# A change to a kernel

A Trainium2 kernel in raw Bass. Each change is traced through the code before it is run; then its result is given, and at the end why.

## The inputs

The reference program's inputs, by name, type and shape:

~~~text
x: float32 [4, 256, 256]
ctx_2048: float32 [4, 256, 256]
L0_xattn_Wq: float32 [256, 256]
L0_xattn_bq: float32 [256]
L0_xattn_Wk: float32 [256, 256]
L0_xattn_bk: float32 [256]
L0_xattn_Wv: float32 [256, 256]
L0_xattn_bv: float32 [256]
L0_xattn_Wo: float32 [256, 256]
L0_xattn_bo: float32 [256]
L0_ffn_positions: int32 [2, 128]
L0_ffn_ln1_w: float32 [256]
L0_ffn_ln2_w: float32 [256]
L0_ffn_q_w: float32 [3072, 256]
L0_ffn_kv_w: float32 [4160, 256]
L0_ffn_o_w: float32 [256, 2048]
L0_ffn_gate_w: float32 [16, 256]
L0_ffn_w1: float32 [16, 352, 256]
L0_ffn_w2: float32 [16, 256, 176]
L0_ffn_sh_gu_w: float32 [704, 256]
L0_ffn_sh_down_w: float32 [256, 352]
L1_xattn_Wq: float32 [256, 256]
L1_xattn_bq: float32 [256]
L1_xattn_Wkv: float32 [256, 512]
L1_xattn_bkv: float32 [512]
L1_xattn_Wp: float32 [256, 256]
L1_xattn_bp: float32 [256]
L1_ffn_gate_weight: float32 [32, 256]
L1_ffn_gate_up_proj: float32 [32, 192, 256]
L1_ffn_down_proj: float32 [32, 256, 96]
~~~

## The kernel

This version passes the check below. Parts that the changes do not touch are left out, as marked.

~~~python
from contextlib import ExitStack
import numpy as np
import concourse.bass as bass
from concourse import mybir
from concourse.alu_op_type import AluOpType as ALU
F32 = mybir.dt.float32
F32R = mybir.dt.float32r
BF16 = mybir.dt.bfloat16
I16 = mybir.dt.int16
ACT = mybir.ActivationFunctionType
AX = mybir.AxisListType
P = 128
B, S, D = 4, 256, 256
T = B * S
NT = T // P
NC = D // P
H, HD = 16, 16
HALF = 512
NHALF = T // HALF
class Counter:
    def __init__(self, sem):
        self.engine, self.sem, self.n = None, sem, 0
# ... lines 23 to 25 left out
    def after(self, instruction):
        self.n += 1
        instruction.then_inc(self.sem, 1)
        self.engine.wait_ge(self.sem, self.n)
class Core:
    def __init__(self, nc, ctx, dram):
        self.nc, self.ctx, self.dram = nc, ctx, dram
# ... lines 33 to 35 left out
    def sb(self, name, shape, dtype=F32, ctx=None):
        return (ctx or self.ctx).enter_context(self.nc.sbuf_tensor(name, shape, dtype))
    def ps(self, name, shape, dtype=F32, ctx=None):
        return (ctx or self.ctx).enter_context(self.nc.psum_tensor(name, shape, dtype))
    def sem(self, name):
        return self.ctx.enter_context(self.nc.semaphore(name))
# ... lines 42 to 45 left out
        self.stages[stage] = (sems, runs + 1)
        return sems, runs
    def column(self, tensor, t):
# ... lines 49 to 55 stand in the diff
    with nc.Block() as block:
        @block.sync
        def _(sp):
# ... lines 59 to 64 stand in the diff
            dve.wait_ge(loaded, 48)
            nc.vector.tensor_copy(c.ident_bf[:], c.ident[:]).then_inc(prepared, 1)
            nc.vector.memset(c.ones[:], 1.0).then_inc(prepared, 1)
            dve.wait_ge(prepared, 2)
def row_statistics(c, src, eps=1e-5, second_eps=None, meanwhile=None):
    nc = c.nc
    before = c.roots
    with nc.Block() as block:
        if meanwhile:
            block.sync(meanwhile)
        @block.vector
        def _(dve):
            step = c.steps.on(dve)
            for t in range(NT):
                ins = nc.vector.bn_stats(c.bn[:, t, :], src[:, t, :])
            step.after(ins)
            for t in range(NT):
                ins = nc.vector.bn_aggr(c.mean_var[:, t, :], c.bn[:, t, :])
            step.after(ins)
            step.after(nc.vector.tensor_scalar(c.stat[:, 0, :], c.mean_var[:, :, 1], eps, None, ALU.add))
            inverse_root(c, dve, step, c.stat[:, 0, :], c.rstd[:])
            step.after(nc.vector.scalar_tensor_tensor(out=c.shift[:], in0=c.mean_var[:, :, 0], scalar=-1.0,
                                                      in1=c.rstd[:], op0=ALU.mult, op1=ALU.mult))
            if second_eps is not None:
                step.after(nc.vector.tensor_tensor(c.stat[:, 0, :], c.mean_var[:, :, 1], c.rstd[:], ALU.mult))
                step.after(nc.vector.tensor_tensor(c.stat[:, 0, :], c.stat[:, 0, :], c.rstd[:], ALU.mult))
                step.after(nc.vector.tensor_scalar(c.stat[:, 0, :], c.stat[:, 0, :], second_eps, None, ALU.add))
                inverse_root(c, dve, step, c.stat[:, 0, :], c.rms[:])
                nc.vector.tensor_tensor(c.scale2[:], c.rstd[:], c.rms[:], ALU.mult)
                step.after(nc.vector.tensor_tensor(c.shift2[:], c.shift[:], c.rms[:], ALU.mult))
        @block.scalar
        def _(act):
            for n in range(1 if second_eps is None else 2):
                act.wait_ge(c.root_asked, before + n + 1)
                nc.scalar.activation(c.stat[:, 1, :], c.stat[:, 0, :], ACT.Sqrt).then_inc(c.root_done, 1)
def inverse_root(c, dve, step, value, out):
# ... lines 101 to 107 left out
    step.after(nc.vector.tensor_tensor(u, r, r, ALU.mult))
    step.after(nc.vector.tensor_tensor(u, u, value, ALU.mult))
    step.after(nc.vector.tensor_scalar(u, u, -0.5, 1.5, ALU.mult, ALU.add))
    step.after(nc.vector.tensor_tensor(out, r, u, ALU.mult))
POOL_HEADS = 11
FIRST_HEADS = 5
def head_attention(c):
    nc = c.nc
    with ExitStack() as ctx:
        w = c.sb("ha_w", [P, NC, 4 * D], ctx=ctx)
        bias = c.sb("ha_bias", [1, 4 * D], ctx=ctx)
        w1 = c.sb("ha_w1", [P, NC, 2 * D], ctx=ctx)
        bias_k1 = c.sb("ha_bias_k1", [1, D], ctx=ctx)
# ... lines 121 to 126 stand in the diff
        ex = [c.sb(f"ha_ex{k}", [P, H, H], ctx=ctx) for k in range(2)]
        at = [c.sb(f"ha_at{k}", [P, H, HD], ctx=ctx) for k in range(2)]
        qk_prod = c.sb("ha_qk_prod", [P, H, H * HD], ctx=ctx)
# ... lines 130 to 135 stand in the diff
        psKV = c.ps("ha_psKV", [P, 2 * D], ctx=ctx)
        ps1 = c.ps("ha_ps1", [P, 2 * D], ctx=ctx)
        psA = c.ps("ha_psA", [P, NC * P], ctx=ctx)
# ... lines 139 to 144 stand in the diff
        qkv_done = c.sem("ha_qkv_done")
        kv1_done = c.sem("ha_kv1_done")
# ... lines 147 to 162 left out
        OWN = 4
        AHEAD = 3
# ... lines 165 to 173 stand in the diff
                for j in range(2):
                    body(i * 2 + (1 + j), (1 + j) % 2)
            for t in range(NT - AHEAD, NT):
                body(t, t % 2)
        def tokens(t):
            return slice(t * P, (t + 1) * P) if isinstance(t, int) else bass.ds(t * P, P)
        def exists(t, ahead):
            return not isinstance(t, int) or t + ahead < NT
        def wait(engine, sem, count):
            if not (isinstance(count, int) and count <= 0):
                engine.wait_ge(sem, count)
        with nc.Block() as block:
# ... lines 186 to 193 stand in the diff
                def norm(t, k):
                    nc.scalar.activation(xn[k][:], c.x[:, t, :], ACT.Identity, scale=c.column(c.rstd, t),
                                         bias=c.column(c.shift, t)).then_inc(normed, 1)
                def take_xT(t, k):
                    act.wait_ge(x_turned, t + 1)
                    nc.scalar.activation(xT[k][:].rearrange("p c t -> p (c t)"), psT[:],
                                         ACT.Copy).then_inc(xT_ready, 1)
                def take_qk(t, k):
                    act.wait_ge(qkv_done, t + 1)
                    nc.scalar.activation(q[k][:].rearrange("p h d -> p (h d)"), psQ[:], ACT.Copy)
                    nc.scalar.activation(kk[k][:].rearrange("p h d -> p (h d)"), psKV[:, 0:D],
                                         ACT.Copy).then_inc(qk_ready, 1)
                def take_v(t, k):
                    wait(act, pv_pool, t - 1)
                    wait(act, pv_dve, t - 1)
                    nc.scalar.activation(vT[k][:].rearrange("p d g -> p g d"),
                                         psKV[:, D:2 * D].rearrange("p (g d) -> p g d", g=H),
                                         ACT.Copy).then_inc(v_ready, 1)
                def take_kv1(t):
                    act.wait_ge(kv1_done, t + 1)
                    nc.scalar.activation(c.kf[:, t, :], ps1[:, 0:D], ACT.Copy)
                    for n in range(NC):
                        ins = nc.scalar.activation(c.vf[:, n, tokens(t)], ps1[:, D + n * P:D + (n + 1) * P],
                                                   ACT.Identity, bias=c.vecs[:, 4 + n:5 + n])
                    ins.then_inc(kv1_ready, 1)
                def exponential(t, k):
                    act.wait_ge(sub_done, t + 1)
                    wait(act, pv_pool, t - 1)
                    nc.scalar.activation(ex[k][:], sc[:], ACT.Exp).then_inc(exp_done, 1)
                def body(t, k):
                    if exists(t, 2):
                        take_qk(t + 2, k)
                    if exists(t, 3):
# ... lines 227 to 233 stand in the diff
                        exponential(t + 1, 1 - k)
                    act.wait_ge(at_turned, t + 1)
                    nc.scalar.activation(aT[:].rearrange("p c t -> p (c t)"), psA[:],
                                         ACT.Copy).then_inc(aT_ready, 1)
                norm(0, 0)
# ... lines 239 to 251 stand in the diff
            @block.tensor
            def _(pe):
                def front(t, k):
# ... lines 255 to 260 left out
                    pe.wait_ge(ctx_loaded[k], loads_of_slot(t, k))
                    wait(pe, v_ready, t)
                    nc.tensor.matmul(psQ[:], c.ones[0:1, 0:P], bias[:, 0:D], start=True, stop=False)
                    for n in range(NC):
                        nc.tensor.matmul(psQ[:], xT[k][:, n, :], w[:, n, 0:D], start=False, stop=(n == NC - 1))
                    nc.tensor.matmul(psKV[:], c.ones[0:1, 0:P], bias[:, D:3 * D], start=True, stop=False)
                    for n in range(NC):
# ... lines 268 to 286 stand in the diff
                    for n in range(NC):
                        ins = nc.tensor.transpose(psA[:, n * P:(n + 1) * P],
                                                  at[k][:, 8 * n:8 * n + 8, :].rearrange("p h d -> p (h d)"),
                                                  c.ident[:])
# ... lines 291 to 293 left out
                    nc.tensor.matmul(psO[:], c.ones[0:1, 0:P], bias[:, 3 * D:4 * D], start=True, stop=False)
# ... lines 295 to 302 left out
            def qk_products(engine, h0, h1, k):
                n = h1 - h0
                return engine.tensor_tensor(qk_prod[:, h0:h1, :].rearrange("p h (g d) -> p h g d", d=HD),
                                            q[k][:, h0:h1, :].unsqueeze(2).to_broadcast([P, n, H, HD]),
                                            kk[k][:].unsqueeze(1).to_broadcast([P, n, H, HD]), ALU.mult)
            def pv_products(engine, h0, h1, k):
                n = h1 - h0
                return engine.tensor_tensor(pv_prod[:, h0:h1, :].rearrange("p h (d g) -> p h d g", g=H),
                                            ex[k][:, h0:h1, :].unsqueeze(2).to_broadcast([P, n, HD, H]),
                                            vT[k][:].unsqueeze(1).to_broadcast([P, n, HD, H]), ALU.mult)
            @block.gpsimd
            def _(pool):
                def qk(t, k):
                    pool.wait_ge(qk_ready, t + 1)
                    wait(pool, scored, t)
                    heads = FIRST_HEADS if isinstance(t, int) and t == 0 else POOL_HEADS
# ... lines 319 to 329 left out
            def _(dve):
# ... lines 331 to 348 left out
                def normalise(t, k):
# ... lines 350 to 354 left out
                    nc.vector.tensor_tensor(ex[k][:], ex[k][:], red[:].unsqueeze(2).to_broadcast([P, H, H]),
                                            ALU.mult).then_inc(prob_ready, 1)
# ... lines 357 to 380 left out
def causal_block(c):
    nc = c.nc
    tile_step = c.sem("cb_tile_step")
    def keep_normed(pool, t):
        nc.gpsimd.tensor_scalar(c.hid[:, t, :], c.x[:, t, :], c.column(c.rstd, t), c.column(c.shift, t),
                                ALU.mult, ALU.add).then_inc(tile_step, 1)
    with ExitStack() as ctx:
        weights = CausalWeights(c, ctx)
        row_statistics(c, c.x, second_eps=1e-6, meanwhile=weights.load_first)
# ... lines 390 to 402 left out
def loads_of_slot(t, k):
    return ((t - k) // 2 + 1) * 16 if isinstance(t, int) else (t - k) * 8 + 16
def norm_to_feature_major(c, name, src, scale, shift, gain=None, tile_work=None):
    nc = c.nc
    with ExitStack() as ctx:
        z = c.sb(name + "_z", [P, NT, D], ctx=ctx)
        groups = [(half, n) for half in range(NHALF) for n in range(NC)]
# ... lines 410 to 414 left out
        def part(x, half, n):
            return c.fT[x][:, n, half * HALF:(half + 1) * HALF]
        with nc.Block() as block:
# ... lines 418 to 428 left out
            def _(pe):
                for g, (half, n) in enumerate(groups):
                    if n == 0:
                        pe.wait_ge(normed_act, half_tiles + (half + 1) * per_half // 2)
                        pe.wait_ge(normed_dve, half_tiles + (half + 1) * per_half // 2)
# ... lines 434 to 438 left out
            def _(dve):
                for t in range(1, NT, 2):
                    nc.vector.tensor_scalar(z[:, t, :], src[:, t, :], scale[:, t:t + 1],
                                            0.0 if shift is None else shift[:, t:t + 1],
                                            ALU.mult, ALU.add).then_inc(normed_dve, 1)
# ... lines 444 to 491 left out
class CausalWeights:
# ... lines 493 to 499 left out
    def load_qkv(self, sp, p):
        sp.dma_start(self.raw[:], self.c.dram["ca_w"][p]).then_inc(self.qkv_loaded, 16)
    def load_wo(self, sp, p):
        sp.dma_start(self.raw_o[:], self.c.dram["ca_wo"][p]).then_inc(self.wo_loaded, 16)
    def load_first(self, sp):
        self.load_qkv(sp, 0)
        self.load_wo(sp, 0)
        sp.dma_start(self.mask_raw[:], self.c.dram["mask"]).then_inc(self.mask_loaded, 16)
def causal_attention(c, weights):
    nc = c.nc
    with ExitStack() as ctx:
# ... lines 511 to 521 left out
        dummy = c.sb("ca_dummy", [P, 1], ctx=ctx)
# ... lines 523 to 527 left out
        mask_ready, zeroed = c.sem("ca_mask_ready"), c.sem("ca_zeroed")
# ... lines 529 to 532 left out
        s_done = c.sem("ca_s_done")
# ... lines 534 to 546 left out
        def projected(j, x):
            if j < 8:
                m, h, half = j // 4, j // 2 % 2, j % 2
# ... lines 550 to 560 left out
        with nc.Block() as block:
# ... lines 562 to 569 left out
            def _(pool):
# ... lines 571 to 579 left out
                def body(p, first, last):
                    for u in range(8):
# ... lines 582 to 585 left out
                        nc.gpsimd.tensor_tensor(e[k][:, P:], e[k][:, P:], inv[:, k, 1:2].to_broadcast([P, 2 * P]),
                                                ALU.mult).then_inc(p_done, 1)
# ... lines 588 to 593 left out
            def _(act):
                nc.scalar.activation(dummy[:], c.ones[:, 0:1], ACT.Exp)
                def split(part, p):
                    if part == 3:
                        act.wait_ge(weights.wo_loaded, p * 16 + 16)
                        wait(act, out_done, p * 4)
                        nc.scalar.activation(wo[0][:], raw_o[:], ACT.Copy).then_inc(w_hi, 1)
                    else:
                        act.wait_ge(weights.qkv_loaded, p * 16 + 16)
                        wait(act, proj_done, p * 12)
                        nc.scalar.activation(w[0][:, part], raw[:, part], ACT.Copy).then_inc(w_hi, 1)
                def evacuate(p, j):
                    act.wait_ge(proj_done, p * 12 + (j + 1))
                    dst, scale = projected(j, 0)
                    nc.scalar.activation(dst, bank_view(j), ACT.Copy, scale=scale).then_inc(proj_hi, 1)
# ... lines 609 to 612 left out
                def body(p, first, last):
                    for s in range(12):
# ... lines 615 to 621 left out
                        if s >= 5 and s % 2 == 1:
# ... lines 623 to 626 left out
                            nc.scalar.activation(oT[0][:, :, b * S:(b + 1) * S], ps_o[:], ACT.Copy).then_inc(oT_hi, 1)
                        if 2 <= s < 10:
                            k = s % 2
                            act.wait_ge(t_done, p * 8 + (s - 1))
                            nc.scalar.activation(pT[k][0][:], ps_t[:], ACT.Copy).then_inc(pT_hi, 1)
# ... lines 632 to 649 left out
            def _(pe):
                def project(p, j):
# ... lines 652 to 656 left out
                    if j < 8:
                        h, half = j // 2 % 2, j % 2
# ... lines 659 to 672 left out
                def scores(p, u):
# ... lines 674 to 683 left out
                    ins.then_inc(s_done, 1)
# ... lines 685 to 702 left out
                def output(j):
                    ch, half = j // 2, j % 2
# ... lines 705 to 753 left out
            def _(dve):
                nc.vector.memset(c.out_t[:], 0.0).then_inc(zeroed, 1)
                dve.wait_ge(weights.mask_loaded, 16)
                nc.vector.tensor_copy(mask[:], mask_raw[:]).then_inc(mask_ready, 1)
                dve.wait_ge(zeroed, 1)
# ... lines 759 to 768 left out
                def add(p, j):
                    ch, half = j // 2, j % 2
# ... lines 771 to 776 left out
                def body(p, first, last):
                    for s in range(12):
# ... lines 779 to 791 left out
                        if s < 8:
                            k, e_s = s % 4, ps_s[s % 2]
                            dve.wait_ge(s_done, p * 8 + (s + 1))
# ... lines 795 to 824 left out
def route(c, name, n_experts, top_k, expert_weights, threshold=None, shared=False):
    nc = c.nc
    width = n_experts + 8
    with ExitStack() as ctx:
# ... lines 829 to 847 left out
        def spread(col, n):
            return col.unsqueeze(2).to_broadcast([P, NT, n])
        with nc.Block() as block:
# ... lines 851 to 854 left out
            def _(act):
                act.wait_ge(expert_weights.gate_loaded, 16)
                nc.scalar.activation(g[0][:], gate[:], ACT.Copy).then_inc(g_hi, 1)
                for k in range(NHALF):
                    act.wait_ge(logits, k + 1)
                    nc.scalar.activation(by_expert[:, k * HALF:(k + 1) * HALF], ps_e[k][:],
                                         ACT.Copy).then_inc(logits_out, 1)
                expert_weights.split_hi(act, 0, 0)
                act.wait_ge(shifted, 1)
                nc.scalar.activation(experts, experts, ACT.Exp).then_inc(exped, 1)
                for k in range(NHALF):
                    act.wait_ge(turned, k + 1)
                    nc.scalar.activation(c.route_t[0:ROWS, k * HALF:(k + 1) * HALF], ps_w[k][:],
                                         ACT.Copy).then_inc(hi_done, 1)
# ... lines 869 to 891 left out
            def _(dve):
# ... lines 893 to 902 left out
                nc.vector.tensor_tensor(experts, ps_l[:], spread(red[:], n_experts), ALU.subtract).then_inc(shifted, 1)
# ... lines 904 to 930 left out
                nc.vector.tensor_tensor(weights[:, :, 0:n_experts], experts, spread(red[:], n_experts),
                                        ALU.mult).then_inc(weighted, 1)
# ... lines 933 to 937 left out
class ExpertWeights:
# ... lines 939 to 947 left out
    def load_first(self, sp):
        sp.dma_start(self.gate[:], self.c.dram[self.name + "_gate"]).then_inc(self.gate_loaded, 16)
        self.load(sp, 0, 0)
        self.load(sp, 1, 1)
    def load(self, sp, ck, k):
        if not (isinstance(ck, int) and ck < 2):
            sp.wait_ge(self.w_lo, ck - 1)
        sp.dma_start(self.raw[k][:], self.c.dram[self.name + "_w"][ck]).then_inc(self.loaded[k], 16)
    def split_hi(self, act, ck, k):
        act.wait_ge(self.loaded[k], loads_of_slot(ck, k))
        if not (isinstance(ck, int) and ck < 2):
            act.wait_ge(self.down_done, ck * 2 - 2)
        self.c.nc.scalar.activation(self.w[k][0][:], self.raw[k][:], ACT.Copy).then_inc(self.w_hi, 1)
# ... lines 961 to 964 left out
def experts(c, name, n_chunks, weights):
    nc = c.nc
    with ExitStack() as ctx:
# ... lines 968 to 977 left out
        zeroed = c.sem(name + "_zeroed")
# ... lines 979 to 994 left out
        with nc.Block() as block:
# ... lines 996 to 1002 left out
            def _(act):
                def take_hi(n, h):
                    act.wait_ge(inner_done, n + 1)
                    nc.scalar.activation(a[h][0][:], inner[h][:], ACT.Copy).then_inc(a_hi, 1)
# ... lines 1007 to 1018 left out
                for ch in range(NC):
                    for h in range(NHALF):
                        nc.scalar.activation(c.out_t[:, ch, h * HALF:(h + 1) * HALF], acc[ch][h][:],
                                             ACT.Copy).then_inc(taken, 1)
            @block.tensor
            def _(pe):
# ... lines 1025 to 1052 left out
                pe.wait_ge(zeroed, 1)
# ... lines 1054 to 1060 left out
            def _(dve):
                nc.vector.memset(zeros[:], 0.0).then_inc(zeroed, 1)
# ... lines 1063 to 1065 left out
                def body(ck, k):
                    for h in range(2):
# ... lines 1068 to 1074 left out
                        nc.vector.tensor_tensor(routed[h][:], ps_r[:], gated[h][:], ALU.mult).then_inc(routed_done, 1)
# ... lines 1076 to 1079 left out
                        nc.vector.tensor_tensor(inner[h][:], ps_u[:], routed[h][:], ALU.mult).then_inc(inner_done, 1)
                in_pairs(dve, n_chunks, body)
                take_lo(2 * n_chunks - 1, 1)
def routed_block(c):
    nc = c.nc
    before = c.roots
    with ExitStack() as ctx:
        weights = ExpertWeights(c, ctx, "rb_moe", 16)
        sq = c.sb("rb_sq", [P, NT, D], ctx=ctx)
        with nc.Block() as block:
# ... lines 1090 to 1093 left out
            def _(dve):
# ... lines 1095 to 1097 left out
                step.after(nc.vector.tensor_scalar(c.stat[:, 0, :], c.stat[:, 0, :], 1.0 / D, 1e-6, ALU.mult, ALU.add))
# ... lines 1099 to 1107 left out
SLOT = 4 * HD
LN255 = float(np.log(255.0))
NPAIR = H // 2
class Operands:
    pass
def quantised_attention(c):
    with ExitStack() as ctx:
# ... lines 1115 to 1118 left out
        def load_weights(sp):
            sp.dma_start(a.w_raw[:], c.dram["qa_w"]).then_inc(a.loaded, 16)
            sp.dma_start(a.bias_q[:], c.dram["qa_bias_q"]).then_inc(a.loaded, 16)
        row_statistics(c, c.x, meanwhile=load_weights)
# ... lines 1123 to 1125 left out
        a.q_parts = c.sb("qa_q_parts", [P, NPAIR, T], BF16, ctx=ctx)
# ... lines 1127 to 1134 left out
def quantise(c, a):
    nc = c.nc
    with ExitStack() as ctx:
        w_raw = a.w_raw
        wq = [c.sb(f"qa_wq{x}", [P, NC, D], F32R, ctx=ctx) for x in range(2)]
        q_rows = c.sb("qa_q_rows", [P, NT, H, 4, HD], BF16, ctx=ctx)
        k_rows = c.sb("qa_k_rows", [P, NT, H, 4, HD], BF16, ctx=ctx)
# ... lines 1142 to 1147 stand in the diff
        sk = c.sb("qa_sk", [P, NT * H], ctx=ctx)
        inv = c.sb("qa_inv_scale", [P, NT * H], ctx=ctx)
# ... lines 1150 to 1153 left out
        q_done = c.sem("qa_q_done")
        rest_ready = c.sem("qa_rest_ready")
# ... lines 1156 to 1162 stand in the diff
        groups = [("v", n) for n in range(NC)] + [("k", n) for n in range(NPAIR)] + [("q", n) for n in range(NPAIR)]
        dve_groups = [g for g, (kind, n) in enumerate(groups) if kind == "q" and n % 4]
        act_groups = [g for g in range(len(groups)) if g not in dve_groups]
        def source(kind, n, t):
            if kind == "v":
                return v_cols[:, n, t * P:(t + 1) * P]
            rows = q_rows if kind == "q" else k_rows
            return rows[:, t, 2 * n:2 * n + 2].rearrange("p h s d -> p (h s d)")
        def target(kind, n):
            if kind == "v":
                return a.v_int[:, :, n * P:(n + 1) * P]
            return (a.q_parts if kind == "q" else a.k_parts)[:, n, :].rearrange("p (t n) -> p t n", t=NT)
        def slot(g):
            return slots[g % 4][:].rearrange("p (t n) -> p t n", t=NT)
        def rows(tensor, part):
            return tensor[:, :, :, part, :].rearrange("p t h d -> p (t h) d")
# ... lines 1179 to 1187 stand in the diff
            @block.scalar
            def _(act):
                def evacuate(g):
                    act.wait_ge(turned, g + 1)
                    nc.scalar.activation(target(*groups[g]), slot(g), ACT.Copy).then_inc(by_act, 1)
                act.wait_ge(a.loaded, 32)
                nc.scalar.activation(wq[0][:], w_raw[:, :, 0:D], ACT.Copy).then_inc(w_hi, 1)
                nc.scalar.activation(a.wp[0][:], w_raw[:, :, D:], ACT.Copy).then_inc(w_hi, 1)
                act.wait_ge(rest_ready, 1)
                nc.scalar.activation(rows(k_rows, 0), rest[:], ACT.Copy).then_inc(part_done, 1)
                act.wait_ge(inv_v_ready, 1)
                for ch in range(NC):
                    nc.scalar.activation(v_ints[:, ch, :], c.vf[:, ch, :], ACT.Copy,
                                         scale=inv_v[:, ch:ch + 1]).then_inc(v_rounded, 1)
                for part in (1, 2):
# ... lines 1203 to 1212 stand in the diff
                pe.wait_ge(w_lo, 1)
                for t in range(NT):
# ... lines 1215 to 1221 left out
                for g, (kind, n) in enumerate(groups):
# ... lines 1223 to 1227 left out
                    if n == 0:
                        if kind == "v":
                            pe.wait_ge(v_ready, NC)
                        elif kind == "k":
                            pe.wait_ge(zeroed, 1)
# ... lines 1233 to 1239 stand in the diff
                    ins.then_inc(turned, 1)
            @block.vector
            def _(dve):
                step = c.steps.on(dve)
                def spread(col):
                    return col.unsqueeze(2).to_broadcast([P, NT * H, HD])
                def integers(out, values, scale, factor):
                    step.after(nc.vector.tensor_reduce(scale, values, AX.X, ALU.max, apply_absolute_value=True))
                    step.after(nc.vector.tensor_scalar(scale, scale, factor / 127.0, 1e-8, ALU.mult, ALU.max))
                    step.after(nc.vector.reciprocal(inv[:], scale))
                    if factor != 1.0:
# ... lines 1251 to 1258 stand in the diff
                for j in range(4):
                    dve.wait_ge(q_done, j + 1)
# ... lines 1261 to 1265 left out
                nc.vector.tensor_tensor(rest[:], rest[:], rows(k_rows, 0), ALU.subtract).then_inc(rest_ready, 1)
                for ch in range(NC):
                    dve.wait_ge(v_rounded, ch + 1)
                    nc.vector.tensor_scalar(v_cols[:, ch, :], v_ints[:, ch, :], 127.0, -127.0, ALU.min,
                                            ALU.max).then_inc(v_ready, 1)
# ... lines 1271 to 1277 stand in the diff
def attend(c, a):
    nc = c.nc
    LAG_T, LAG_V = 2, 3
    with ExitStack() as ctx:
        q_now = c.sb("qa_q_now", [P, NPAIR, P], BF16, ctx=ctx)
# ... lines 1283 to 1288 left out
        at = c.sb("qa_at", [P, H, HD], ctx=ctx)
        dummy = c.sb("qa_dummy", [P, 1], ctx=ctx)
        ps_s = [c.ps(f"qa_s{k}", [P, T], ctx=ctx) for k in range(2)]
        ps_t = [c.ps(f"qa_t{k}", [P, T], BF16, ctx=ctx) for k in range(2)]
# ... lines 1293 to 1298 stand in the diff
        exp_done = c.sem("qa_exp_done")
        t_done = c.sem("qa_t_done")
# ... lines 1301 to 1310 left out
        def tokens(t):
            return slice(t * P, (t + 1) * P) if isinstance(t, int) else bass.ds(t * P, P)
        with nc.Block() as block:
# ... lines 1314 to 1322 stand in the diff
            @block.tensor
            def _(pe):
                def scores(t, h):
                    pe.wait_ge(exp_done, t * H + h + 1)
                    r0 = (h % 2) * SLOT
                    for half in range(2):
                        ins = nc.tensor.matmul(ps_s[h % 2][:, half * HALF:(half + 1) * HALF],
                                               q_now[r0:r0 + 3 * HD, h // 2, :],
                                               a.k_parts[r0:r0 + 3 * HD, h // 2, half * HALF:(half + 1) * HALF],
                                               start=True, stop=True)
                    ins.then_inc(s_done, 1)
# ... lines 1334 to 1339 left out
                def weigh(t, h):
# ... lines 1341 to 1343 left out
                    for n in range(NT):
                        ins = nc.tensor.matmul(ps_o[:, h, :], pT[h % 2][:, n * P:(n + 1) * P],
                                               a.v_int[:, n, h * HD:(h + 1) * HD], start=(n == 0), stop=(n == NT - 1))
# ... lines 1347 to 1355 left out
                def lagging(t, s, lag, work):
                    if s >= lag:
                        work(t, s - lag)
                    elif not (isinstance(t, int) and t == 0):
                        work(t - 1, H + s - lag)
# ... lines 1361 to 1367 stand in the diff
                        if h == 5 and not first:
                            turn_output(t - 1)
# ... lines 1370 to 1376 left out
            def _(dve):
# ... lines 1378 to 1380 left out
                def finish(t):
                    dve.wait_ge(inv_done, t + 1)
                    dve.wait_ge(pv_done, t + 1)
                    nc.vector.tensor_tensor(at[:], ps_o[:], inv[:].unsqueeze(2).to_broadcast([P, H, HD]),
                                            ALU.mult).then_inc(at_done, 1)
                def split_lo(t):
                    dve.wait_ge(a_hi, t + 1)
                    for ch in range(NC):
                        ins = nc.vector.scalar_tensor_tensor(out=a.aT[1][:, ch, tokens(t)], in0=ps_a[:, ch, :],
                                                             scalar=a.sv[:, ch:ch + 1],
                                                             in1=f32(a.aT[0][:, ch, tokens(t)]), op0=ALU.mult,
# ... lines 1392 to 1396 left out
                def body(t, first):
                    for h in range(H):
                        if h == 3 and not first:
                            finish(t - 1)
                        dve.wait_ge(s_done, t * H + (h + 1))
# ... lines 1402 to 1404 left out
                        nc.vector.tensor_scalar(shift[:, h % 4:h % 4 + 1], top[:, h % 4:h % 4 + 1],
                                                a.sq[:, t, h:h + 1], LN255, ALU.mult, ALU.add).then_inc(shift_done, 1)
                        if not (first and h < 2) and h % 2 == 0:
# ... lines 1408 to 1410 left out
                                take(t - 1, H - 2)
                        if h == 2 and not first:
# ... lines 1413 to 1418 stand in the diff
                finish(NT - 1)
                split_lo(NT - 1)
            @block.scalar
            def _(act):
                nc.scalar.activation(dummy[:], c.ones[:, 0:1], ACT.Exp).then_inc(exp_done, 2)
                def take(t, h):
                    act.wait_ge(t_done, t * H + (h + 1))
                    nc.scalar.activation(pT[h % 2][:], ps_t[h % 2][:].bitcast(I16), ACT.Copy).then_inc(out_act, 1)
                def split_hi(t):
                    act.wait_ge(a_turned, t + 1)
                    for ch in range(NC):
                        ins = nc.scalar.activation(a.aT[0][:, ch, tokens(t)], ps_a[:, ch, :], ACT.Copy,
                                                   scale=a.sv[:, ch:ch + 1])
                    ins.then_inc(a_hi, 1)
                def body(t, first):
                    for h in range(H):
                        if h % 2 == 1:
                            if h >= 2:
                                take(t, h - 2)
                            elif not first:
                                take(t - 1, H - 1)
                        act.wait_ge(shift_done, t * H + (h + 1))
                        nc.scalar.activation(e[h % 4][:], ps_s[h % 2][:], ACT.Exp, bias=shift[:, h % 4:h % 4 + 1],
                                             scale=a.sq[:, t, h:h + 1],
                                             accum_out=total[:, t, h:h + 1]).then_inc(exp_done, 1)
                        if h == 6 and not first:
# ... lines 1445 to 1448 left out
def project_out(c, a):
    nc = c.nc
    with ExitStack() as ctx:
        bank = [c.ps(f"qa_out{k}", [P, HALF], ctx=ctx) for k in range(4)]
        done, out = c.sem("qa_out_done"), c.sem("qa_out_out")
        with nc.Block() as block:
            @block.tensor
            def _(pe):
                for j in range(4):
                    out_ch, half = j // 2, j % 2
                    for n, (x, y) in enumerate(PASSES):
                        for ch in range(NC):
                            ins = nc.tensor.matmul(bank[j][:], a.wp[x][:, ch, out_ch * P:(out_ch + 1) * P],
                                                   a.aT[y][:, ch, half * HALF:(half + 1) * HALF],
# ... lines 1463 to 1465 left out
            def _(act):
                for j in range(4):
                    out_ch, half = j // 2, j % 2
                    act.wait_ge(done, j + 1)
                    nc.scalar.activation(c.out_t[:, out_ch, half * HALF:(half + 1) * HALF], bank[j][:],
# ... lines 1471 to 1473 left out
def threshold_block(c):
    with ExitStack() as ctx:
        weights = ExpertWeights(c, ctx, "tb_moe", 32)
        row_statistics(c, c.x, meanwhile=weights.load_first)
# ... lines 1478 to 1481 left out
def build(nc, dram, out):
    with ExitStack() as ctx:
        c = Core(nc, ctx, dram)
# ... lines 1485 to 1487 left out
        c.ones = c.sb("ones", [P, P])
# ... lines 1489 to 1498 left out
        c.kf = c.sb("kf", [P, NT, D])
        c.vf = c.sb("vf", [P, NC, T])
# ... lines 1501 to 1507 stand in the diff
        quantised_attention(c)
        threshold_block(c)
# ... lines 1510 to 1518 left out
def chunks(gate, up, down, sizes, n_chunks):
    rows = n_chunks * P
    pad = lambda m: np.concatenate([m, np.zeros((rows - len(m), D), np.float32)])
    turned = lambda m: pad(m).reshape(n_chunks, P, NC, P).transpose(0, 3, 2, 1).reshape(n_chunks, P, NC * P)
    of_row = np.repeat(np.arange(len(sizes)), sizes)
    select = np.zeros((P, rows), np.float32)
    for part in range(2):
        select[ROWS * part + of_row, np.arange(len(of_row))] = 1.0
    select = select.reshape(P, n_chunks, P).transpose(1, 0, 2)
    return np.concatenate([turned(gate), turned(up), pad(down).reshape(n_chunks, P, D), select], axis=2)
def arrays_of(inputs):
# ... lines 1530 to 1533 left out
    out["ctx_tiles"] = ctx_t.reshape(NT, P, NC, P).transpose(0, 3, 2, 1)
# ... lines 1535 to 1553 left out
    w1, w2, sh = a["L0_ffn_w1"], a["L0_ffn_w2"], a["L0_ffn_sh_gu_w"]
# ... lines 1555 to 1564 left out
def kernel(**inputs):
# ... lines 1566 to 1569 left out
    dram = {n: nc.dram_tensor("in_" + n, v.shape, mybir.dt.from_np(v.dtype), kind="ExternalInput").ap()
# ... lines 1571 to 1576 left out
~~~

## The check

Each version is built for the chip and then run in the instruction-level simulator with its race detector on. The run must end, and the outputs must be finite and agree with the reference within bounds. A version can fail by a data race, a semaphore race, a deadlock, NaN or inf, wrong values, a read of memory that it has not written, or a refusal by the build. The simulator fills memory that was never written with NaN and refuses most reads of bytes that still belong to an earlier tile.

## Change 1, to the kernel above

~~~diff
--- before.py
+++ after.py
@@ -49,7 +49,7 @@
         return tensor[:, t:t + 1] if isinstance(t, int) else tensor[:, bass.ds(t, 1)]
 def f32(ap):
     return ap.bitcast(F32)
-def load_constants(c):
+def load_constants(c, load_weights):
     nc = c.nc
     loaded = c.sem("const_loaded")
     prepared = c.sem("const_prepared")
@@ -59,6 +59,7 @@
             sp.dma_start(c.x[:], c.dram["x"]).then_inc(loaded, 16)
             sp.dma_start(c.ident[:], c.dram["ident"]).then_inc(loaded, 16)
             sp.dma_start(c.vecs[:], c.dram["vecs"]).then_inc(loaded, 16)
+            load_weights(sp)
             sp.wait_ge(loaded, 48)
         @block.vector
         def _(dve):
@@ -121,6 +122,7 @@
         xn = [c.sb(f"ha_xn{k}", [P, D], ctx=ctx) for k in range(2)]
         xT = [c.sb(f"ha_xT{k}", [P, NC, P], ctx=ctx) for k in range(2)]
         cT = [c.sb(f"ha_cT{k}", [P, NC, P], ctx=ctx) for k in range(2)]
+        cT1 = [c.sb(f"ha_cT1{k}", [P, NC, P], ctx=ctx) for k in range(2)]
         q = [c.sb(f"ha_q{k}", [P, H, HD], ctx=ctx) for k in range(2)]
         kk = [c.sb(f"ha_k{k}", [P, H, HD], ctx=ctx) for k in range(2)]
         vT = [c.sb(f"ha_v{k}", [P, HD, H], ctx=ctx) for k in range(2)]
@@ -130,6 +132,7 @@
         pv_prod = c.sb("ha_pv_prod", [P, H, HD * H], ctx=ctx)
         sc = c.sb("ha_sc", [P, H, H], ctx=ctx)
         red = c.sb("ha_red", [P, H], ctx=ctx)
+        dummy = c.sb("ha_dummy", [P, 1], ctx=ctx)
         aT = c.sb("ha_aT", [P, NC, P], ctx=ctx)
         psT = c.ps("ha_psT", [P, NC * P], ctx=ctx)
         psQ = c.ps("ha_psQ", [P, D], ctx=ctx)
@@ -139,6 +142,7 @@
         psO = c.ps("ha_psO", [P, D], ctx=ctx)
         w_loaded, w1_loaded = c.sem("ha_w_loaded"), c.sem("ha_w1_loaded")
         ctx_loaded = [c.sem(f"ha_ctx_loaded{k}") for k in range(2)]
+        ctx1_loaded = [c.sem(f"ha_ctx1_loaded{k}") for k in range(2)]
         normed = c.sem("ha_normed")
         x_turned = c.sem("ha_x_turned")
         xT_ready = c.sem("ha_xT_ready")
@@ -165,9 +169,12 @@
         def load_weights(sp):
             sp.dma_start(w[:], c.dram["ha_w"]).then_inc(w_loaded, 16)
             sp.dma_start(bias[:], c.dram["ha_bias"]).then_inc(w_loaded, 16)
+            for k in range(2):
+                sp.dma_start(cT[k][:], c.dram["ctx_tiles"][k]).then_inc(ctx_loaded[k], 16)
             sp.dma_start(w1[:], c.dram["qa_wkv"]).then_inc(w1_loaded, 16)
             sp.dma_start(bias_k1[:], c.dram["qa_bias_k"]).then_inc(w1_loaded, 16)
-        row_statistics(c, c.x, meanwhile=load_weights)
+        load_constants(c, load_weights)
+        row_statistics(c, c.x)
         def turns(engine, body):
             body(0, 0)
             with engine.Fori(0, (NT - 1 - AHEAD) // 2) as i:
@@ -186,8 +193,11 @@
             @block.sync
             def _(sp):
                 def load(t, k):
+                    if not (isinstance(t, int) and t < 2):
+                        sp.wait_ge(qkv_done, t - 1)
+                        sp.dma_start(cT[k][:], c.dram["ctx_tiles"][t]).then_inc(ctx_loaded[k], 16)
                     wait(sp, kv1_done, t - 1)
-                    sp.dma_start(cT[k][:], c.dram["ctx_tiles"][t]).then_inc(ctx_loaded[k], 16)
+                    sp.dma_start(cT1[k][:], c.dram["ctx_tiles"][t]).then_inc(ctx1_loaded[k], 16)
                 in_pairs(sp, NT, load)
             @block.scalar
             def _(act):
@@ -227,7 +237,7 @@
                         norm(t + 3, 1 - k)
                     if exists(t, 2):
                         take_v(t + 2, k)
-                        take_kv1(t + 2)
+                    take_kv1(t)
                     if exists(t, 3):
                         take_xT(t + 3, 1 - k)
                     if exists(t, 1):
@@ -239,13 +249,12 @@
                 norm(1, 1)
                 take_xT(0, 0)
                 norm(2, 0)
+                nc.scalar.activation(dummy[:], c.ones[:, 0:1], ACT.Exp)
                 take_qk(0, 0)
                 take_v(0, 0)
-                take_kv1(0)
                 take_xT(1, 1)
                 take_qk(1, 1)
                 take_v(1, 1)
-                take_kv1(1)
                 take_xT(2, 0)
                 exponential(0, 0)
                 turns(act, body)
@@ -268,19 +277,22 @@
                         ins = nc.tensor.matmul(psKV[:], cT[k][:, n, :], w[:, n, D:3 * D], start=False,
                                                stop=(n == NC - 1))
                     ins.then_inc(qkv_done, 1)
+                def project_kv1(t, k):
                     if isinstance(t, int) and t == 0:
                         pe.wait_ge(w1_loaded, 32)
+                    pe.wait_ge(ctx1_loaded[k], loads_of_slot(t, k))
                     wait(pe, kv1_ready, t)
                     nc.tensor.matmul(ps1[:, 0:D], c.ones[0:1, 0:P], bias_k1[:], start=True, stop=False)
                     for n in range(NC):
-                        nc.tensor.matmul(ps1[:, 0:D], cT[k][:, n, :], w1[:, n, 0:D], start=False, stop=(n == NC - 1))
+                        nc.tensor.matmul(ps1[:, 0:D], cT1[k][:, n, :], w1[:, n, 0:D], start=False, stop=(n == NC - 1))
                     for out in range(NC):
                         for n in range(NC):
                             ins = nc.tensor.matmul(ps1[:, D + out * P:D + (out + 1) * P],
-                                                   w1[:, n, D + out * P:D + (out + 1) * P], cT[k][:, n, :],
+                                                   w1[:, n, D + out * P:D + (out + 1) * P], cT1[k][:, n, :],
                                                    start=(n == 0), stop=(n == NC - 1))
                     ins.then_inc(kv1_done, 1)
                 def body(t, k):
+                    project_kv1(t, k)
                     if exists(t, 3):
                         front(t + 3, 1 - k)
                     pe.wait_ge(at_ready, t + 1)
@@ -1142,6 +1154,7 @@
         v_cols = c.sb("qa_v_cols", [P, NC, T], BF16, ctx=ctx)
         qf = c.sb("qa_qf", [P, NT * H, HD], ctx=ctx)
         ints = c.sb("qa_ints", [P, NT * H, HD], I16, ctx=ctx)
+        k_ints = c.sb("qa_k_ints", [P, NT * H, HD], BF16, ctx=ctx)
         q_ints = c.sb("qa_q_ints", [P, NT * H, HD], I16, ctx=ctx)
         v_ints = c.sb("qa_v_ints", [P, NC, T], I16, ctx=ctx)
         rest = c.sb("qa_rest", [P, NT * H, HD], ctx=ctx)
@@ -1156,7 +1169,7 @@
         part_done = c.sem("qa_part_done")
         inv_v_ready, v_rounded = c.sem("qa_inv_v_ready"), c.sem("qa_v_rounded")
         v_ready = c.sem("qa_v_ready")
-        q_first, q_copied = c.sem("qa_q_first"), c.sem("qa_q_copied")
+        q_rows_ready = c.sem("qa_q_rows_ready")
         zeroed = c.sem("qa_zeroed")
         turned, by_act, by_dve = c.sem("qa_turned"), c.sem("qa_turned_act"), c.sem("qa_turned_dve")
         sq, kf = a.sq[:].rearrange("p t h -> p (t h)"), c.kf[:].rearrange("p t (h d) -> p (t h) d", d=HD)
@@ -1179,9 +1192,9 @@
         with nc.Block() as block:
             @block.gpsimd
             def _(pool):
-                nc.gpsimd.memset(rows(k_rows, 3), 0.0).then_inc(zeroed, 1)
                 pool.wait_ge(w_hi, 1)
                 nc.gpsimd.tensor_tensor(wq[1][:], w_raw[:, :, 0:D], f32(wq[0][:]), ALU.subtract).then_inc(w_lo, 1)
+                nc.gpsimd.memset(rows(k_rows, 3), 0.0).then_inc(zeroed, 1)
                 nc.gpsimd.memset(rows(q_rows, 3), 0.0).then_inc(zeroed, 1)
                 pool.wait_ge(w_hi, 2)
                 nc.gpsimd.tensor_tensor(a.wp[1][:], w_raw[:, :, D:], f32(a.wp[0][:]), ALU.subtract).then_inc(w_lo, 1)
@@ -1203,10 +1216,6 @@
                     act.wait_ge(rest_ready, part + 1)
                     nc.scalar.activation(rows(k_rows, part), rest[:], ACT.Copy).then_inc(part_done, 1)
                 for g in act_groups:
-                    if groups[g] == ("k", 4):
-                        act.wait_ge(q_first, 1)
-                        for part in (1, 2):
-                            nc.scalar.activation(rows(q_rows, part), rows(q_rows, 0), ACT.Copy).then_inc(q_copied, 1)
                     evacuate(g)
             @block.tensor
             def _(pe):
@@ -1233,7 +1242,7 @@
                             pe.wait_ge(part_done, 3)
                         else:
                             pe.wait_ge(zeroed, 2)
-                            pe.wait_ge(q_copied, 2)
+                            pe.wait_ge(q_rows_ready, 3)
                     for t in range(NT):
                         ins = nc.tensor.transpose(slots[g % 4][:, t * P:(t + 1) * P], source(kind, n, t),
                                                   c.ident_bf[:])
@@ -1251,8 +1260,8 @@
                         step.after(nc.vector.tensor_scalar(inv[:], inv[:], factor, None, ALU.mult))
                     step.after(nc.vector.tensor_tensor(out, values, spread(inv[:]), ALU.mult))
                 integers(ints[:], kf, sk[:], 1.0)
-                step.after(nc.vector.tensor_scalar(rest[:], ints[:], 127.0, -127.0, ALU.min, ALU.max))
-                nc.vector.tensor_tensor(rest[:], rest[:], spread(sk[:]), ALU.mult).then_inc(rest_ready, 1)
+                step.after(nc.vector.tensor_scalar(k_ints[:], ints[:], 127.0, -127.0, ALU.min, ALU.max))
+                nc.vector.tensor_tensor(rest[:], k_ints[:], spread(sk[:]), ALU.mult).then_inc(rest_ready, 1)
                 step.after(nc.vector.tensor_reduce(a.sv[:], c.vf[:], AX.X, ALU.max, apply_absolute_value=True))
                 step.after(nc.vector.tensor_scalar(a.sv[:], a.sv[:], 1.0 / 127.0, 1e-8, ALU.mult, ALU.max))
                 nc.vector.reciprocal(inv_v[:], a.sv[:]).then_inc(inv_v_ready, 1)
@@ -1271,7 +1280,9 @@
                 dve.wait_ge(part_done, 2)
                 nc.vector.tensor_tensor(rest[:], rest[:], rows(k_rows, 1), ALU.subtract).then_inc(rest_ready, 1)
                 integers(q_ints[:], qf[:], sq, HD ** -0.5)
-                nc.vector.tensor_scalar(rows(q_rows, 0), q_ints[:], 127.0, -127.0, ALU.min, ALU.max).then_inc(q_first, 1)
+                for part in range(3):
+                    nc.vector.tensor_scalar(rows(q_rows, part), q_ints[:], 127.0, -127.0, ALU.min,
+                                            ALU.max).then_inc(q_rows_ready, 1)
                 for g in dve_groups:
                     dve.wait_ge(turned, g + 1)
                     nc.vector.tensor_copy(target(*groups[g]), slot(g)).then_inc(by_dve, 1)
@@ -1293,6 +1304,7 @@
         ps_o = c.ps("qa_o", [P, H, HD], ctx=ctx)
         ps_a = c.ps("qa_a", [P, NC, P], ctx=ctx)
         q_ready = c.sem("qa_q_ready")
+        q_first = c.sem("qa_q_first")
         s_done = c.sem("qa_s_done")
         top_done = c.sem("qa_top_done")
         shift_done = c.sem("qa_shift_done")
@@ -1314,9 +1326,8 @@
             @block.gpsimd
             def _(pool):
                 def body(t, first):
-                    for half in range(2):
-                        if not first:
-                            pool.wait_ge(s_done, t * H - (H // 2) * (1 - half))
+                    for half in range(0 if first else 2):
+                        pool.wait_ge(s_done, t * H - (H // 2) * (1 - half))
                         heads = slice(half * NPAIR // 2, (half + 1) * NPAIR // 2)
                         nc.gpsimd.tensor_copy(q_now[:, heads], a.q_parts[:, heads, tokens(t)]).then_inc(q_ready, 1)
                 tiles(pool, body)
@@ -1361,7 +1372,10 @@
                 def body(t, first):
                     for h in range(H):
                         if h % (H // 2) == 0:
-                            pe.wait_ge(q_ready, t * 2 + (h // (H // 2) + 1))
+                            if first:
+                                pe.wait_ge(q_first, 1)
+                            else:
+                                pe.wait_ge(q_ready, t * 2 + (h // (H // 2) - 1))
                         scores(t, h)
                         lagging(t, h, LAG_T, turn)
                         lagging(t, h, LAG_V, weigh)
@@ -1413,6 +1427,7 @@
                             invert(t - 1)
                         if h == 7 and not first:
                             split_lo(t - 1)
+                nc.vector.tensor_copy(q_now[:], a.q_parts[:, :, 0:P]).then_inc(q_first, 1)
                 tiles(dve, body)
                 take(NT - 1, H - 2)
                 invert(NT - 1)
@@ -1501,7 +1516,6 @@
         c.route_t = c.sb("route_t", [2 * ROWS, T], F32R)
         c.scale2 = c.sb("scale2", [P, NT])
         c.shift2 = c.sb("shift2", [P, NT])
-        load_constants(c)
         head_attention(c)
         causal_block(c)
         routed_block(c)
~~~

### Trace

1. Hunks in order.
 - `load_constants` takes `load_weights` and calls it on the sync queue before `sp.wait_ge(loaded, 48)`.
 - New `cT1` pair, `dummy` and `ctx1_loaded` pair.
 - `load_weights` also loads `cT[0]` and `cT[1]`. `load_constants` moves from `build` into `head_attention`, before `row_statistics(c, c.x)`.
 - `load` guards `cT` with `qkv_done`, and `cT1` with `kv1_done`.
 - ACT: `take_kv1(t)` replaces `take_kv1(t + 2)`, two prologue calls go, and a dummy Exp is added.
 - PE: `project_kv1` is split from `front` and called first in `body`.
 - `quantise`: `k_ints` is new, `q_first`/`q_copied` become `q_rows_ready`, a Pool memset moves, and DVE writes all three q parts.
 - `attend`: tile 0 of `q_now` is written by DVE under a new `q_first`, and the `q_ready` counts shift.

2. Are constants read before they are loaded? The only calls between the old and new place are the allocations at the head of `head_attention`. `load_constants` still runs before `row_statistics(c, c.x)`, the first printed reader of `c.x`. `loaded` still receives exactly three increments of 16, because the weight loads use `w_loaded`, `ctx_loaded` and `w1_loaded`. The weight DMAs may outlive the block, but their readers wait: PE has `pe.wait_ge(ctx_loaded[k], loads_of_slot(t, k))` and `pe.wait_ge(w1_loaded, 32)`. The `w_loaded` wait lies in lines 295 to 302, not printed and not altered.

3. `ctx_loaded` counts. Slot 0 gets 16 in the early load, then tiles 2, 4, 6. `loads_of_slot(0,0)` = 16, (2,0) = 32, (6,0) = 64. At t=3, k=1 it is ((3 - 1) // 2 + 1) * 16 = 32, its second load. The last, t=7, k=1, is 64. `load(0)` and `load(1)` skip the `cT` load, provided `in_pairs` passes the first pair as plain integers; its body is left out.

4. Can a `cT` reload overwrite live data, now that it no longer waits for `kv1_done`? `load(2,0)` waits `qkv_done >= 1`, which is incremented by the last psKV matmul of `front(0)`. The other old readers, the ps1 matmuls, now read `cT1[k]`. PE matmuls complete in program order, as the Trainium skill's TensorE page states, so all reads of `cT[0]` for tile 0 precede it. Two loads also never share a semaphore in flight: the second is issued only after PE passed the wait for the first. That closes both the memory and the semaphore question.

5. `cT1` likewise. `load(2,0)` waits `kv1_done >= 1`, set by `project_kv1(0)`, which waited `ctx1_loaded[0] >= 16`. Slot 1 gets tiles 1, 3, 5, 7: 16 to 64. `turns` gives `body(0,0)`, then t=1 with k=1 and t=2 with k=0, up to t=4, then 5, 6, 7 with `t % 2`, so `cT1[k]` matches its loader's slot.

6. Deadlock among SP, PE and ACT? Front(2) must run before `body(0)`. It needs the second load of `cT[0]`, issued once `qkv_done` is 1; SP reaches it because `load(0)` and `load(1)` have no blocking waits. SP then stops at `kv1_done >= 1`. PE in `body(0)` runs `project_kv1(0)` with `cT1[0]` from `load(0)`, giving `kv1_done` = 1; SP proceeds to `load(3)`, whose `qkv_done >= 2` is already met, so `front(3)` gets its `cT[1]`. Middle trip t=3: SP holds in `load(5)` at `kv1_done >= 4` only after issuing `cT` for 5; before `cT` for 6, PE needs `project_kv1(3)`, which is first in `body(3)` and gives 4. `front(6)` follows. Last, t=7: no front, and `project_kv1(7)` needs `cT1` for 7, which waits `kv1_done >= 6`, already met.

7. ACT side. In `body(0)`, `take_qk(2)` needs front(2), whose `v_ready` 2 came from the prologue's `take_v(1)`. `take_kv1(0)` needs `kv1_done` 1, which PE gives before `front(3)`. Then `take_xT(3)` follows `norm(3)`, and PE's `front(3)` needs `v_ready` 3 from `take_v(2)`, earlier in this same body. `project_kv1(1)` waits `kv1_ready >= 1`, from `take_kv1(0)`. So there is no cycle, and every t from 0 to 7 is evacuated, the call being unconditional. `ps1` is 512 fp32, one bank, rewritten only after `kv1_ready`.

8. Do accumulation groups in `ps1` disturb each other? The groups run one after another, and a later start clears only bits, not data, as the Trainium skill's PSUM page says. The finished columns remain.

9. Dummy Exp reads `c.ones[:, 0:1]`, written under `prepared` in `load_constants`, and writes a buffer printed with no reader. The operands are SBUF fp32, legal on ACT.

10. `k_ints`: bf16 holds integers up to 127 exactly. `step.after` covers its writer before `rest` reads it. The values equal the former fp32 ones. The multiply has bf16 and fp32 inputs, as the existing `rest` minus `rows(k_rows, 0)` subtraction already combines.

11. `zeroed`: the k memset still comes before the q memset, so 1 and 2 keep their meaning. The memset touches only part 3, while ACT writes parts 0 to 2. The move changes only timing, and `w_hi` comes from ACT without Pool.

12. q parts: `integers` ends with `step.after` on `q_ints`, then three DVE writes to disjoint parts give `q_rows_ready` 3. PE waits 3 and `zeroed` 2 before the first q transpose. DVE does not wait on a q turn before writing them, so no cycle arises. ACT's removed wait guarded only its removed copies; `evacuate` still waits `turned`. Lines 1223 to 1227 are not shown.

13. `attend` counts. First tile: PE waits `q_first >= 1` at h=0 and h=8; DVE copies the whole `[P, 8, 128]` before `tiles(dve, body)`. At t=1 PE waits 2+0-1 = 1, then 2+1-1 = 2; Pool's t=1 gives exactly those. At t=7: 13 and 14, of 14 increments in all.

14. Is Pool's first write of `q_now` ordered after DVE's? Pool at t=1 half 0 waits `s_done >= 8`, which follows PE scores, which follow `q_first`. Half 1 waits 16. Pairs 0 to 3 serve heads 0 to 7, so their reads are finished too. `s_done` is attached to matmuls, a completion signal per the Trainium skill's PSUM page.

15. Space: `cT1` adds 2 KiB and `k_ints` 4 KiB per partition. The total cannot be formed from the printed lines. Net semaphore growth is two.

16. Weighing: no fault is found. The riskiest new access is the early-released reload of `cT[k]`, closed by `sp.wait_ge(qkv_done, t - 1)` with all kv1 reads moved to `cT1`. The forecast is a pass; what risk remains is in the unseen `in_pairs` and the space total.

Verdict before the run: it passes the check (chance of passing: 88 in 100).

### Result

The version passed the check.

## Why change 1 passed

A near version deadlocked:

~~~text
DeadlockException: Deadlock detected!
simulate(): machine quiescent with 9 timeline(s) still parked — deadlock:
  Core 0: PE waits for SP, SP waits for PE.
  The program has branches, so an instruction said to be still to come may never run.
  Core 0: PE is stuck at I-404 (EventSemaphore, just before kernel.py:272): ha_ctx_loaded1 (Sem106) is 16 and must be >= 32. SP I-167 (DMACopy, kernel.py:198) would add 16, but comes 2 instructions after I-159, where SP is stuck.
[cut]
~~~

From that version to this one:

~~~diff
--- before.py
+++ after.py
@@ -238,4 +238,5 @@
                     if exists(t, 2):
                         take_v(t + 2, k)
+                    take_kv1(t)
                     if exists(t, 3):
                         take_xT(t + 3, 1 - k)
@@ -245,5 +246,4 @@
                     nc.scalar.activation(aT[:].rearrange("p c t -> p (c t)"), psA[:],
                                          ACT.Copy).then_inc(aT_ready, 1)
-                    take_kv1(t)
                 norm(0, 0)
                 norm(1, 1)
@@ -293,7 +293,7 @@
                     ins.then_inc(kv1_done, 1)
                 def body(t, k):
+                    project_kv1(t, k)
                     if exists(t, 3):
                         front(t + 3, 1 - k)
-                    project_kv1(t, k)
                     pe.wait_ge(at_ready, t + 1)
                     for n in range(NC):
~~~

The place where this could most easily break is the order of `project_kv1(t, k)` and `front(t + 3, 1 - k)` on PE. SP issues its loads in order, and `load(2)` holds at `wait(sp, kv1_done, t - 1)`, a wait for 1, before `load(3)` can refill `cT[1]`.

`front(3)` waits for `loads_of_slot(3, 1)` = ((3 - 1) // 2 + 1) * 16 = 32, and the early load supplies only 16. The version that passes runs `project_kv1(0, 0)` first. Besides the `w1` weights, loaded early, it needs only `cT1[0]`, which `load(0)` fetches without waiting, and it raises `kv1_done` to 1. SP then reaches `load(3)`, whose `qkv_done >= 2` is already met.

The near version called `front` first. Its message shows PE at `ha_ctx_loaded1` with 16 against 32, and SP stopped at I-159, two instructions before the DMA I-167 that would add 16. The message does not print the semaphore of I-159, but the code leaves only the `kv1_done` wait of `load(2)`: PE stands in `front(3)`, so the earlier fronts have already met the `qkv_done` waits of 1 and 2. The increment that frees SP then stood behind PE's own blocked wait.

The rule comes from the code and the message: an in-order queue cannot pass a wait whose release needs a later instruction of the same queue. The early `cT` refill is kept safe by `sp.wait_ge(qkv_done, t - 1)`, since all kv1 reads use `cT1`.

The trace in hindsight. The forecast was right. Step 6 decided it: it put `project_kv1(0)` before `front(3)`, followed SP to `kv1_done >= 1`, and recounted trips 3 and 7 correctly. The near version's deadlock is the cycle it ruled out.

Step 3 rested on the left-out body of `in_pairs`, step 6 on PE's prologue, which is not printed, and step 15 on a space total that cannot be formed. The pass settles those doubts for the build and the simulator. A run on a chip was not run.

To carry over. When a change splits one buffer's loads into two on a single in-order DMA queue, check that the consumer work that releases the queue's next wait is issued before any wait on a load queued behind it.
